# A change to a kernel

A Trainium2 kernel in raw Bass. Each change is traced through the code before it is run; then its result is given, and at the end why.

## The inputs

From the reference program:

~~~python
kernel_name = 'mk_seq_postln_d1_jaxref_r8_bf8921'
_drawn_inputs = setup_inputs
def setup_inputs(seed: int=0):
    np.random.seed(seed)
    _w = jnp.asarray
    def _L0_attn_setup():
        import jax, jax.numpy as jnp
        import numpy as np
        DIM = 128
        HEADS = 16
        DIM_HEAD = 64
        key = jax.random.key(seed)
        ks = jax.random.split(key, 6)
        inner = HEADS * DIM_HEAD
        s = lambda fan_in: 1.0 / np.sqrt(fan_in)
        return {'x': jax.random.normal(ks[0], (4, 512, DIM), dtype=jnp.float32), 'W_qkv': jax.random.normal(ks[1], (DIM, inner * 3), dtype=jnp.float32) * s(DIM), 'W_f': jax.random.normal(ks[2], (DIM_HEAD, DIM_HEAD), dtype=jnp.float32) * s(DIM_HEAD), 'b_f': jax.random.normal(ks[3], (DIM_HEAD,), dtype=jnp.float32) * 0.01, 'W_out': jax.random.normal(ks[4], (inner, DIM), dtype=jnp.float32) * s(inner), 'b_out': jax.random.normal(ks[5], (DIM,), dtype=jnp.float32) * 0.01}
    _L0_attn_in = _L0_attn_setup()
    def _L0_ffn_setup():
        import jax, jax.numpy as jnp
        import numpy as np
        NUM_EXPERTS = 8
        TOP_K = 2
        key = jax.random.key(seed)
        ks = jax.random.split(key, 6)
        B, S, D, F = (2, 256, 128, 512)
        E = NUM_EXPERTS
        sd = 1.0 / np.sqrt(D)
        sf = 1.0 / np.sqrt(F)
        return {'x': jax.random.normal(ks[0], (B, S, D), dtype=jnp.float32), 'gate_w': jax.random.normal(ks[1], (E, D), dtype=jnp.float32) * sd, 'w1': jax.random.uniform(ks[2], (F, E, D), dtype=jnp.float32, minval=-sd, maxval=sd), 'b1': jax.random.uniform(ks[3], (E, F), dtype=jnp.float32, minval=-sd, maxval=sd), 'w2': jax.random.uniform(ks[4], (D, E, F), dtype=jnp.float32, minval=-sf, maxval=sf), 'b2': jax.random.uniform(ks[5], (E, D), dtype=jnp.float32, minval=-sf, maxval=sf)}
    _L0_ffn_in = _L0_ffn_setup()
    _d = {'L0_attn_x': _L0_attn_in['x'], 'L0_attn_W_qkv': _L0_attn_in['W_qkv'], 'L0_attn_W_f': _L0_attn_in['W_f'], 'L0_attn_b_f': _L0_attn_in['b_f'], 'L0_attn_W_out': _L0_attn_in['W_out'], 'L0_attn_b_out': _L0_attn_in['b_out'], 'L0_ffn_gate_w': _L0_ffn_in['gate_w'], 'L0_ffn_w1': _L0_ffn_in['w1'], 'L0_ffn_b1': _L0_ffn_in['b1'], 'L0_ffn_w2': _L0_ffn_in['w2'], 'L0_ffn_b2': _L0_ffn_in['b2']}
    _x0 = _d['L0_attn_x']
    _d['L0_attn_x'] = jax.random.normal(jax.random.fold_in(jax.random.key(seed), 1), (8, 512, 128), dtype=_x0.dtype)
    del _x0
    return _d
def setup_inputs(seed=0):
    import zlib
    import numpy as np
    out = dict(_drawn_inputs(seed))
    spreads = {}
    factors = {'L0_attn_b_f': 8.0, 'L0_attn_b_out': 4.464, 'L0_ffn_b1': 7.025, 'L0_ffn_b2': 4.959}
    for name, (base, spread) in spreads.items():
        noise = np.random.default_rng([zlib.crc32(name.encode()), seed]).standard_normal(out[name].shape)
        drawn = base * np.exp(spread * noise) if base else spread * noise
        out[name] = jnp.asarray(drawn.astype(out[name].dtype))
    for name, factor in factors.items():
        out[name] = (out[name] * factor).astype(out[name].dtype)
    return out
~~~

## The kernel

This version passes the check below. Parts that the changes do not touch are left out, as marked.

~~~python
from contextlib import ExitStack
import numpy as np
import concourse.bass as bass
from concourse import mybir
ALU = mybir.AluOpType
ACT = mybir.ActivationFunctionType
AX_X = mybir.AxisListType.X
F32 = mybir.dt.float32
F32R = mybir.dt.float32r
BF16 = mybir.dt.bfloat16
I32 = mybir.dt.int32
U32 = mybir.dt.uint32
ds = bass.ds
P = 128
D = 128
B, S = 8, 512
N = B * S
TILES = S // P
# ... lines 19 to 21 left out
E, F = 8, 512
FC = F // P
TOPK = 2
PIECES = TILES * TOPK
BLK = 256
NBLK = (N * TOPK + E * (BLK - 1)) // BLK
REGION = N + BLK
SAFE = 6
EARLY = -(-(SAFE * S * TOPK - E * (BLK - 1)) // BLK)
LATE = NBLK - EARLY
ERAS = (4, SAFE, B - 1, B)
def whole(batches):
    return (batches * S * TOPK + E * (BLK - 1)) // BLK
NEEDS = [max(EARLY + E, whole(4)) if g < 4 else whole(6) if g < 6 else whole(g + 1) for g in range(B)]
# ... lines 36 to 41 stand in the diff
XS_ROWS = E * REGION + BLK
NOWHERE = E * REGION
# ... lines 44 to 49 left out
W_ROW = F + FC + FC * D + D
_C = {}
_at = 0
for _name, _n in (("ident", P), ("tri", P), ("ones", P), ("mask", CH * 32), ("iota", E), ("dest", B * TILES * TOPK),
                  ("first", E), ("block", NBLK), ("step", 16), ("turn", len(ERAS) * E), ("take", 2), ("spread", HD)):
# ... lines 55 to 58 left out
def shape_constants():
    c = np.zeros((P, C_COLS), np.float32)
    def put(name, value):
        lo, hi = _C[name]
        value = np.asarray(value, np.float32).reshape(-1, hi - lo)
        c[:len(value) if len(value) > 1 else P, lo:hi] = value
# ... lines 65 to 74 left out
    turn = np.where(np.arange(len(ERAS) * E) % E == E - 1, 1 - E, 1)
# ... lines 76 to 82 left out
def program(nc, x, xT, wqkvT, wf, bf, wout, bout, gwT, w12, consts, out):
    ctx = ExitStack()
    with ctx:
        def sb(name, shape, dt=F32):
            return ctx.enter_context(nc.sbuf_tensor(name, shape, dt))
        def pb(name, shape, dt=F32):
            return ctx.enter_context(nc.psum_tensor(name, shape, dt))
        def sem(name):
            return ctx.enter_context(nc.semaphore(name))
        xs = nc.dram_tensor("expert_rows", [XS_ROWS, ROW], F32, kind="Internal").ap()
        ys = nc.dram_tensor("expert_results", [TOPK * N, D], F32, kind="Internal").ap()
        cst = sb("cst", [P, _C["spread"][0]])
        def con(name, rows=P):
            lo, hi = _C[name]
            return cst[0:rows, lo:hi]
        x_raw = sb("x_raw", [P, B * TILES, D])
        xT_raw = sb("xT_raw", [P, N])
        x1 = sb("x1", [P, B * TILES, D])
        wq_hi, wq_lo = sb("wq_hi", [P, HD], F32R), sb("wq_lo", [P, HD], F32R)
        wk_hi, wk_lo = sb("wk_hi", [P, HD], F32R), sb("wk_lo", [P, HD], F32R)
        vo = sb("vo", [P, H * D])
        xT_hi, xT_lo = sb("xT_hi", [P, S], F32R), sb("xT_lo", [P, S], F32R)
        x_hi, x_lo = sb("x_hi", [P, TILES, D], F32R), sb("x_lo", [P, TILES, D], F32R)
        k_hi, k_lo = sb("k_hi", [P, TILES, HD], F32R), sb("k_lo", [P, TILES, HD], F32R)
        q_act = sb("q_act", [P, CH, S])
        gm = sb("gm", [P, HD])
        mixed = sb("mixed", [P, CH, D])
# ... lines 110 to 116 stand in the diff
        bf_col = sb("bf_col", [P, 1])
        bout_col = sb("bout_col", [P, 1])
# ... lines 119 to 123 left out
        rn = sb("rn", [P, 2, S])
# ... lines 125 to 134 left out
        tope = sb("tope", [P, TILES, 8])
        den = sb("den", [P, 2, TILES])
        topf = sb("topf", [P, TILES, TOPK])
        hot = sb("hot", [P, TILES, TOPK, E])
        hot_sum = sb("hot_sum", [P, TILES + 1, E], BF16)
# ... lines 140 to 146 stand in the diff
        upto = sb("upto", [1, 5, E])
        run = [sb(f"run{i}", [1, 16 + len(ERAS) * E]) for i in range(2)]
# ... lines 149 to 153 left out
        jump = sb("jump", [1, len(ERAS) * E])
        endi = sb("endi", [1, E], I32)
        tab = sb("tab", [1, 3, NBLK])
        tabi = sb("tabi", [1, 2, NBLK], I32)
        wqkvT_sb = q_act[:, :, :].rearrange("p c s -> p (c s)")[:, 0:3 * HD].rearrange("p (c d) -> p c d", d=D)
        q_space = q_act[:, :, :].rearrange("p c s -> p (c s)")
        spread_raw = q_space[:, 3 * HD:4 * HD].rearrange("p (c d) -> p c d", d=P)
        woutd = x1[:, 0:2 * CH, :].rearrange("p (c a) d -> p c a d", a=2)
# ... lines 162 to 170 stand in the diff
        xrow = [space[:, 2 * u * ROW:2 * (u + 1) * ROW].rearrange("p (c d) -> p c d", d=ROW)
                for space, fit in ((kT_space, 7), (rn_space, ROW_SLOTS - 7)) for u in range(fit)]
        w_raw = [xT_raw[:, u * W_ROW:(u + 1) * W_ROW] for u in range(3)] + [
            x_raw[:, :, :].rearrange("p c d -> p (c d)")[:, u * W_ROW:(u + 1) * W_ROW] for u in range(SLOTS - 3)]
        w2_raw = [w[:, F + FC:W_ROW - D].rearrange("p (c n) -> p c n", c=FC) for w in w_raw]
        b2_bc = [w[:, None, W_ROW - D:].broadcast_to([P, 2, D]) for w in w_raw]
        x1_space = x1[:, :, :].rearrange("p c d -> p (c d)")
        pair = [space[:, i * TILES * TOPK * D:(i + 1) * TILES * TOPK * D].rearrange("p (t k d) -> p t k d", k=TOPK, d=D)
                for space, i in ((x1_space, 0), (x1_space, 1), (x1_space, 2), (x1_space, 3), (qn_space, 0), (qn_space, 1), (x1_space, 0), (x1_space, 1))]
# ... lines 180 to 185 left out
        psO_z = psO[:, :].rearrange("p (t d) -> p t d", d=D)
# ... lines 187 to 189 left out
        psY2 = [bank[:, 0:2 * D].rearrange("p (t d) -> p t d", d=D) for bank in (psG[:, 1, :], psS)]
# ... lines 191 to 194 left out
        in_c, in_fold, in_x0, in_x, in_small = (sem(n) for n in ("in_c", "in_fold", "in_x0", "in_x", "in_small"))
        cleared, zero_ready, filled = (sem(n) for n in ("cleared", "zero_ready", "filled"))
        cast, fold_pe, fold_hi, fold_lo, mean_pe, gwc_ready = (
            sem(n) for n in ("cast", "fold_pe", "fold_hi", "fold_lo", "mean_pe", "gwc_ready"))
        xT_h, xT_l, x_h, x_l = (sem(n) for n in ("xT_h", "xT_l", "x_h", "x_l"))
        kT_pe, kT_done, kr_pe, k_h, k_l, q_pe, q_done, g_pe, g_done, m_pe, m_first, m_second = (
# ... lines 201 to 214 stand in the diff
        f_last = [sem(f"f_last{h}") for h in range(2)]
        N_STEPS, LN_STEPS, ST_STEPS, ROUTE_STEPS = 3, 12, 2 * TILES, 22
        TOP_AT, HOT_AT = 10, 13
        class Steps:
            def __init__(self, eng, which, done):
                self.eng, self.which, self.n = eng, which, done
            def __call__(self, ins):
                ins.then_inc(self.which, 1)
                self.n = self.n + 1
            def wait(self):
                self.eng.wait_ge(self.which, self.n)
        def wait_alone(eng, which, value):
            eng.wait_ge(which, value)
# ... lines 228 to 231 left out
        def _(sp):
            wqkv_v = wqkvT.rearrange("(c p) d -> p c d", p=P)
            sp.dma_start(wqkvT_sb[:, CH:2 * CH, :], wqkv_v[:, CH:2 * CH, :]).then_inc(in_fold, 16)
            sp.wait_ge(cleared, 1)
            for r in (0, DH):
                sp.dma_start(wfd[r:r + DH, r:r + DH], wf).then_inc(in_fold, 16)
            sp.dma_start(xT_raw[:, 0:S], xT[:, 0:S]).then_inc(in_x0, 16)
            sp.dma_start(wqkvT_sb[:, 0:CH, :], wqkv_v[:, 0:CH, :]).then_inc(in_fold_q, 16)
            x_v = x.rearrange("(t p) d -> p t d", p=P)
            sp.dma_start(wqkvT_sb[:, 2 * CH:, :], wqkv_v[:, 2 * CH:, :]).then_inc(in_fold_v, 16)
            sp.wait_ge(cleared, 2)
            wout_v = wout.rearrange("(c a p) n -> a p c n", a=2, p=DH)
            for a in range(2):
                sp.dma_start(woutd[DH * a:DH * a + DH, :, a, :], wout_v[a]).then_inc(in_fold_v, 16)
            sp.dma_start(x_raw[:, 0:TILES, :], x_v[:, 0:TILES, :]).then_inc(in_xr0, 16)
            sp.dma_start(spread_raw[:, :, :], consts[:, _C["spread"][0]:C_COLS].rearrange("p (c d) -> p c d", d=P)).then_inc(in_spread, 16)
            sp.dma_start(xT_raw[:, S:N], xT[:, S:]).then_inc(in_x, 16)
            sp.dma_start(x_raw[:, TILES:, :], x_v[:, TILES:, :]).then_inc(in_x, 16)
            sp.wait_ge(zero_ready, 2)
            sp.dma_start(xs[NOWHERE:NOWHERE + BLK, :].rearrange("(p f) c -> p f c", p=P), zeros[:, :, :]).then_inc(filled, 16)
            def load_weights(n):
                expert = sp.value_load(tabi[0:1, 0, n:n + 1], min_val=0, max_val=E - 1)
                sp.dma_start(w_raw[n % SLOTS], w12[ds(expert, 1), :, :].rearrange("a p n -> (a p) n")).then_inc(e_w[n % SLOTS], 16)
            def load_rows(n):
# ... lines 256 to 262 stand in the diff
            y_v = ys.rearrange("(p t k) d -> p t k d", p=P, k=TOPK)
            def fetch(g):
                wait_stored(NEEDS[g])
                if g >= 6:
                    sp.wait_ge(f_out[g - 6], 16)
                sp.dma_start(pair[g], y_v[:, g * TILES:(g + 1) * TILES, :, :]).then_inc(f_in[g], 16)
            def clear_end(ex):
                end = sp.value_load(endi[0:1, ex:ex + 1], min_val=ex * REGION, max_val=(ex + 1) * REGION - BLK)
                sp.dma_start(xs[ds(end, BLK), :].rearrange("(p f) c -> p (f c)", p=P),
                             zeros[:, :, :].rearrange("p f c -> p (f c)")).then_inc(padded, 16)
            def wait_stored(blocks_):
                for u in range(min(ROW_SLOTS, blocks_)):
                    sp.wait_ge(e_out[u], 32 * ((blocks_ - 1 - u) // ROW_SLOTS + 1))
            for n in range(SLOTS, NBLK):
                if 11 <= n < 15:
                    if n == 11:
                        sp.wait_ge(ends, 1)
                    for ex in (2 * (n - 11), 2 * (n - 11) + 1):
                        clear_end(ex)
                if n == EARLY:
                    sp.wait_ge(table, 4)
                    sp.wait_ge(filled, 16)
                    sp.wait_ge(padded, 16 * E)
                    for which in scattered_last:
                        sp.wait_ge(which, 16 * TILES * TOPK)
                if n >= ROW_SLOTS:
                    sp.wait_ge(e_out[n % ROW_SLOTS], 32 * (n // ROW_SLOTS))
                load_rows(n)
                sp.wait_ge(e_y, n - SLOTS + 1)
# ... lines 292 to 296 left out
            sp.wait_ge(f_out[1], 16)
            for h in range(2):
                at = slice((B - 1) * TILES + 2 * h, (B - 1) * TILES + 2 * h + 2)
                sp.dma_start(pair[B - 1][:, 2 * h:2 * h + 2, :, :], y_v[:, at, :, :]).then_inc(f_last[h], 16)
            sp.wait_ge(f_norm_dve, 2)
            sp.dma_start(out_v[:, B * TILES - 2:, :], pair[B - 1][:, 2:, 1, :]).then_inc(f_out[B - 1], 16)
            for g in range(B):
                sp.wait_ge(f_out[g], 16 if g < B - 1 else 32)
        @block.gpsimd
        def _(pool):
            pool.memset(wfd[:, :], 0.0).then_inc(cleared, 1)
            pool.memset(x1[:, 0:2 * CH, :], 0.0).then_inc(cleared, 1)
            def low(out_, full_, hi_):
                return pool.tensor_tensor(out_, full_, hi_.bitcast(F32), ALU.subtract)
            def scatter(o, pieces):
                if pieces[0] == 0:
                    pool.wait_ge(filled_rows, o + 1)
# ... lines 314 to 333 stand in the diff
            def store(n):
                pool.wait_ge(e_y, n + 1)
                u, r = n % SLOTS, n % ROW_SLOTS
# ... lines 337 to 345 stand in the diff
            mm = pe.matmul
            def three(outp, a_hi, a_lo, b_hi, b_lo, start=True, stop=True):
# ... lines 348 to 356 left out
            mm(psS[:, 0:E], con("ones"), gw[:, :], start=True, stop=True).then_inc(mean_pe, 1)
            pe.wait_ge(in_fold_q, 16)
            for c in range(CH):
                last = mm(psG[:, c // 4, c % 4 * P:(c % 4 + 1) * P], wqkvT_sb[:, c, :], wfd[:, :], start=True, stop=True)
# ... lines 361 to 367 stand in the diff
                        pe.wait_ge(fold_lo, 3)
                    last = mm((psO, psS, psG[:, 0, :], psG[:, 1, :])[cc // 2][:, cc % 2 * 256:(cc % 2 + 1) * 256],
# ... lines 370 to 372 left out
            def logits(p):
                pe.wait_ge(zT_done, p + 1)
                pe.wait_ge(route, ROUTE_STEPS * p)
                for j in range(TILES):
                    last = mm(psS_l[:, j, :], zT[:, j * P:(j + 1) * P], gwc[:, :], start=True, stop=True)
                last.then_inc(l_pe, 1)
                for j in range(TILES):
                    last = pe.transpose(psO_z[:, j, :], zT[:, j * P:(j + 1) * P], con("ident"))
                last.then_inc(z_pe, 1)
            def ranks(o):
                pe.wait_ge(route, ROUTE_STEPS * o + HOT_AT)
                mm(psS_c[:, :, :], tri_b[:, :], hot_sum[:, :, :], start=True, stop=False)
                for j in range(TILES):
                    last = mm(psS_c[:, j + 1:, :], ones_b[:, :], hot_sum[:, j:j + 1, :].broadcast_to([P, TILES - j, E]),
                              start=False, stop=j == TILES - 1)
                last.then_inc(c_pe, 1)
            def attention(b):
                cur, prev, old = b < B, 1 <= b <= B, b >= 2
# ... lines 391 to 423 left out
                def output(c):
                    if c == 0:
                        pe.wait_ge(m_first, b)
                        pe.wait_ge(x1_done, TILES * p)
# ... lines 428 to 449 left out
                def gram(h, tiles):
# ... lines 451 to 462 left out
                    if tiles[-1] == TILES - 1:
                        last.then_inc(g_pe, 1)
                def mix(half):
# ... lines 466 to 472 left out
                    last.then_inc(m_pe, 1)
# ... lines 474 to 508 left out
            def turn_rows(n):
# ... lines 510 to 514 left out
                for c in range(2):
                    last = pe.transpose(psX2[bank_of(n)][:, c * P:(c + 1) * P], xrow[n % ROW_SLOTS][:, c, 0:D], con("ident"))
                last.then_inc(e_T, 1)
# ... lines 518 to 536 left out
            for n in range(NBLK + 2):
# ... lines 538 to 540 left out
                    logits(B - 1)
                if 1 <= n <= NBLK:
# ... lines 543 to 549 stand in the diff
            def hi(out_, in_, func=ACT.Copy, **kw):
                return act.activation(out_, in_, func, **kw)
# ... lines 552 to 559 left out
            hi(xT_hi[:, :], xT_raw[:, 0:S]).then_inc(xT_h, 1)
            for i, (to, src) in enumerate(((wk_hi[:, 0:512], psA[:, 1, 0:512]), (wk_hi[:, 512:], psA[:, 1, 512:]),
                                           (wq_hi[:, :], psG[:, :, :].rearrange("p a s -> p (a s)")))):
                act.wait_ge(fold_pe, (1, 1, 2)[i])
                hi(to, src).then_inc(fold_hi, 1)
            def exponents(o):
# ... lines 566 to 577 stand in the diff
                    act.activation(x1[:, p * TILES + j, :], psO_z[:, j, :], ACT.Identity,
                                   bias=ln[:, 3, j:j + 1], scale=ln[:, 1, j:j + 1]).then_inc(x1_done, 1)
            def attention(b):
                cur, prev, old = b < B, 1 <= b <= B, b >= 2
                p, o = b - 1, b - 2
                def key(c):
# ... lines 584 to 588 left out
                    hi(kT[:, n % KT_SLOTS, :], bankA[c % 2], ACT.Relu, bias=bf_col[:, 0:1]).then_inc(kT_done, 1)
                def key_hi(c):
                    act.wait_ge(kr_pe, CH * b + c + 1)
                    if c == 0:
                        act.wait_ge(g_pe, 2 * b)
                    hi(k_hi[:, :, c * P:(c + 1) * P], bankA[2 + c % 2].rearrange("p (t d) -> p t d", d=P)).then_inc(k_h, 1)
                def query(c):
# ... lines 596 to 601 left out
                    hi(q_act[:, c, :], bankA[c % 4], ACT.Relu, bias=bf_col[:, 0:1]).then_inc(q_done, 1)
                if cur:
# ... lines 604 to 606 left out
                    act.wait_ge(g_pe, 2 * b)
                    hi(x_hi[:, :, :], x_raw[:, b * TILES:(b + 1) * TILES, :]).then_inc(x_h, 1)
                for c in range(CH):
                    if cur and c + 1 < CH:
                        key(c + 1)
                    if cur:
                        key_hi(c)
                    if old and c == 3:
                        exponents(o)
                    if old and c == 6:
                        fill(o)
                if cur:
                    for c in range(CH):
                        query(c)
                    if b == 0:
                        act.wait_ge(fold_pe, 5)
                        hi(vo[:, 1024:], psG[:, :, :].rearrange("p a s -> p (a s)")).then_inc(fold_hi, 1)
                if cur:
                    if prev:
                        first_norm(p)
                    if b + 1 < B:
                        if b == 0:
# ... lines 629 to 643 stand in the diff
            for b in range(B + 1):
                attention(b)
            act.activation(warm[:, 1:2], zeros[:, 0, 0:1], ACT.Gelu_apprx_tanh).then_inc(warmed, 1)
            def last_norm(g):
                act.wait_ge(f_ln, LN_STEPS * (1 if g < 4 else 2 if g < 6 else g - 3))
                some = TILES if g < B - 1 else 2
                for t in range(some):
                    i = g * TILES + t
                    act.activation(pair[g][:, t, 1, :], pair[g][:, t, 0, :], ACT.Identity,
                                   bias=ln[:, 3, i:i + 1], scale=ln[:, 1, i:i + 1]).then_inc(f_norm, 1)
# ... lines 654 to 664 left out
            for n in range(NBLK + 1):
                if n < NBLK:
                    act.wait_ge(e_T, n + 1)
                    if n >= 2:
                        act.wait_ge(e_up, FC * (n - 1))
                    v = n % 2
# ... lines 671 to 680 stand in the diff
            for g in range(3, B):
                last_norm(g)
        @block.vector
        def _(dve):
            def lo(out_, full_, hi_):
                return dve.tensor_tensor(out_, full_, hi_.bitcast(F32), ALU.subtract)
            def norm_steps(step, cols):
# ... lines 688 to 690 left out
                step(dve.tensor_scalar(y.bitcast(I32), v.bitcast(I32), -0.5, RSQRT_SEED, ALU.mult, ALU.add))
# ... lines 692 to 698 left out
                step.wait()
                step(dve.scalar_tensor_tensor(nb, mv[:, cols, 0], -1.0, y, ALU.mult, ALU.mult))
# ... lines 701 to 707 stand in the diff
            dve.wait_ge(cleared_row, 6)
            dve.wait_ge(in_c, 16)
            dve.tensor_copy(ones_b[:, :], con("ones")).then_inc(cast, 1)
            dve.tensor_copy(tri_b[:, :], con("tri")).then_inc(cast, 1)
            dve.tensor_copy(base[:, :], con("first")).then_inc(cast, 1)
# ... lines 713 to 719 left out
            dve.scalar_tensor_tensor(gwc[:, :], psS[:, 0:E], -1.0 / D, gw[:, :], ALU.mult, ALU.add).then_inc(gwc_ready, 1)
            first_ = con("first", 1)
# ... lines 722 to 724 left out
            def count(lo_, n):
                tb.wait()
                tb(dve.tensor_tensor(full[:, 0:n * E, :], hist[:, lo_:lo_ + n, :].rearrange("p r e -> p (r e)")[:, :, None].broadcast_to([1, n * E, 16]),
                                     con("step", 1)[:, None, :].broadcast_to([1, n * E, 16]), ALU.is_gt))
# ... lines 729 to 731 left out
            def running(pair, n, shifts):
                for i, by in enumerate(shifts):
                    old, new = pair[i % 2], pair[(i + 1) % 2]
                    tb(dve.tensor_tensor(new[:, 16:16 + n], old[:, 16:16 + n], old[:, 16 - by:16 - by + n], ALU.add))
                    tb.wait()
                return pair[len(shifts) % 2]
            def place_blocks(cum, n):
                eras = n // E
                tb(dve.scalar_tensor_tensor(at_row[:, 0:n].rearrange("p (a e) -> p a e", e=E), at_row[:, 0:n].rearrange("p (a e) -> p a e", e=E),
                                            float(BLK), first_[:, None, :].broadcast_to([1, eras, E]), ALU.mult, ALU.add))
                tb.wait()
# ... lines 743 to 754 stand in the diff
                tb(dve.tensor_reduce(tab[:, to, 0:n], scaled, AX_X, ALU.add))
                tb.wait()
            def write_table(lo_, n):
                tb(dve.scalar_tensor_tensor(tab[:, 2, 0:n], con("block", 1)[:, 0:n], float(BLK), tab[:, 1, 0:n], ALU.mult, ALU.add))
                tb.wait()
                dve.tensor_copy(tabi[:, 0, lo_:lo_ + n], tab[:, 0, 0:n]).then_inc(table, 1)
                dve.tensor_scalar(tabi[:, 1, lo_:lo_ + n], tab[:, 2, 0:n], at_row[:, 0:1], float(NOWHERE), ALU.add, ALU.min).then_inc(table, 1)
            def early_table(part):
                A, cum = run_e[0], run_e[0]
                if part == 0:
                    tb.wait()
                    tb(dve.tensor_scalar(hist[:, 0, :], hist[:, 2, :], -float(BLK - 1), None, ALU.add))
                    count(0, 3)
                    tb(dve.tensor_tensor(A[:, 16:16 + E], upto[:, 0, :], upto[:, 1, :], ALU.min))
                    tb.wait()
                    tb(dve.tensor_tensor(A[:, 16 + E:16 + 2 * E], upto[:, 0, :], A[:, 16:16 + E], ALU.subtract))
                if part == 1:
                    tb.wait()
                    running(run_e, 2 * E, (1, 2, 4, 8))
# ... lines 774 to 785 stand in the diff
                if part == 0:
                    count(3, 2)
                    tb(dve.tensor_scalar(taken[:, 1:], cum_e[:, 16:16 + 2 * E], float(EARLY), None, ALU.min))
                    tb(dve.tensor_tensor(run[0][:, 16 + E:16 + n], upto[:, 2:5, :].rearrange("p r e -> p (r e)"),
                                         upto[:, 1:4, :].rearrange("p r e -> p (r e)"), ALU.subtract))
                    tb(dve.tensor_copy(run[0][:, 16:16 + E], upto[:, 1, :]))
                    tb.wait()
                    tb(dve.tensor_tensor(share[:, :], taken[:, 1:], taken[:, 0:2 * E], ALU.subtract))
                    tb.wait()
                    tb(dve.tensor_tensor(run[0][:, 16:16 + 2 * E], run[0][:, 16:16 + 2 * E], share[:, :], ALU.subtract))
                if part == 1:
                    tb.wait()
                    cum = running(run, n, (1, 2, 4, 8, 16))
                    tb(dve.tensor_tensor(at_row[:, 0:E], share[:, 0:E], cum[:, 15:15 + E], ALU.subtract))
                    tb(dve.tensor_tensor(at_row[:, E:n], upto[:, 1:4, :].rearrange("p r e -> p (r e)"), cum[:, 15 + E:15 + n], ALU.subtract))
                    tb.wait()
                    tb(dve.tensor_tensor(at_row[:, E:2 * E], at_row[:, E:2 * E], share[:, E:], ALU.add))
# ... lines 803 to 813 stand in the diff
                    self.o, self.step = o, Steps(dve, route, ROUTE_STEPS * o + 1)
                def pick(self):
                    step = self.step
                    wait_alone(dve, step.which, step.n)
                    for j in range(TILES):
                        step(dve.max(top[:, j, :], logit[:, j, :]))
                    wait_alone(dve, step.which, step.n)
                    for j in range(TILES):
                        step(dve.max_index(topi[:, j, :], top[:, j, :], logit[:, j, :]))
                    step(dve.tensor_tensor(topd[:, :, :], top[:, :, :], top[:, :, 0:1].broadcast_to([P, TILES, 8]), ALU.subtract))
                def mark(self):
                    step = self.step
                    step.wait()
                    step(dve.tensor_copy(topf[:, :, :], topi[:, :, 0:TOPK]))
                    step.wait()
                    step(dve.tensor_tensor(hot[:, :, :, :].rearrange("p t k e -> p (t k) e"),
                                           con("iota")[:, None, :].broadcast_to([P, TILES * TOPK, E]),
                                           topf[:, :, :].rearrange("p t k -> p (t k)")[:, :, None].broadcast_to([P, TILES * TOPK, E]),
                                           ALU.is_equal))
                    step.wait()
                    step(dve.tensor_tensor(hot_sum[:, 0:TILES, :], hot[:, :, 0, :], hot[:, :, 1, :], ALU.add))
                def weigh(self):
                    step, o = self.step, self.o
                    dve.wait_ge(exp_done, o + 1)
                    step(dve.tensor_reduce(den[:, 0, :], tope[:, :, :], AX_X, ALU.add))
# ... lines 839 to 851 stand in the diff
                    dve.wait_ge(c_pe, o + 1)
                    step(dve.tensor_tensor(rank[:, :, :], psS_c[:, 0:TILES, :], base[:, None, :].broadcast_to([P, TILES, E]), ALU.add))
                    step.wait()
                    step(dve.tensor_tensor(base[:, :], base[:, :], psS_c[:, TILES, :], ALU.add))
                    step(dve.tensor_tensor(picked[:, :, :, :], hot[:, :, :, :],
                                           rank[:, :, None, :].broadcast_to([P, TILES, TOPK, E]), ALU.mult))
# ... lines 858 to 864 stand in the diff
                dve.wait_ge(z_pe, p + 1)
                st = Steps(dve, st_step, ST_STEPS * p)
                for j in range(TILES):
                    st(dve.bn_stats(stats[:, j, :], psO_z[:, j, :]))
                wait_alone(dve, st.which, st.n)
# ... lines 870 to 872 left out
            def scale_logits(p):
                norm_steps(Steps(dve, ln_step, LN_STEPS * p), slice(0, TILES))
                dve.wait_ge(ln_step, LN_STEPS * (p + 1))
                dve.wait_ge(l_pe, p + 1)
                dve.tensor_tensor(logit[:, :, :], psS_l, ln[:, 1, 0:TILES][:, :, None].broadcast_to([P, TILES, E]),
                                  ALU.mult).then_inc(route, 1)
            def attention(b):
                cur, prev, old = b < B, 1 <= b <= B, b >= 2
# ... lines 881 to 897 left out
                def mixed_second():
                    dve.wait_ge(m_pe, 2 * b + 2)
                    dve.wait_ge(o_pe, CH * b)
                    dve.tensor_copy(mixed[:, CH // 2:, :], bankA[3].rearrange("p (c d) -> p c d", d=D)).then_inc(m_second, 1)
                for c in range(CH):
                    if prev:
                        normalise(c)
                    if cur and c:
# ... lines 906 to 918 stand in the diff
                if b == 0:
                    dve.wait_ge(in_spread, 16)
# ... lines 921 to 929 left out
                if old:
                    router.place()
                if cur:
                    dve.wait_ge(ksum_done, CH // 2 * (b + 1))
# ... lines 934 to 942 stand in the diff
                    ns(dve.tensor_scalar(rn[:, 0, :], psG[:, 1, :], NORM_EPS, None, ALU.add))
                    ns.wait()
                    for h in range(2):
                        half = slice(h * S // 2, (h + 1) * S // 2)
                        ns(dve.reciprocal(rn[:, 1, half], rn[:, 0, half]))
# ... lines 948 to 953 stand in the diff
            def result(n):
                u, r = n % SLOTS, n % ROW_SLOTS
# ... lines 956 to 960 left out
                for c in range(2):
                    dve.scalar_tensor_tensor(yrow[u][:, c, :], yrow[u][:, c, :], xrow[r][:, c, D + 1:D + 2], xrow[r][:, c, 0:D],
                                             ALU.mult, ALU.add).then_inc((e_y1, e_y)[c], 1)
            def last_means(g, tiles, arrived):
# ... lines 965 to 971 left out
                wait_alone(dve, st.which, st.n)
# ... lines 973 to 977 left out
            last_router = Router(B - 1)
            for n in range(NBLK + 2):
                if n >= 2:
# ... lines 981 to 1000 stand in the diff
                    last_chain(*CHAIN_AT[n])
# ... lines 1002 to 1009 left out
def kernel(L0_attn_x, L0_attn_W_qkv, L0_attn_W_f, L0_attn_b_f, L0_attn_W_out, L0_attn_b_out,
# ... lines 1011 to 1015 left out
    x = np.asarray(L0_attn_x).reshape(N, D)
    w1 = np.transpose(np.asarray(L0_ffn_w1), (1, 2, 0))
    b1 = np.transpose(np.asarray(L0_ffn_b1).reshape(E, FC, P), (0, 2, 1))
    w2 = np.transpose(np.asarray(L0_ffn_w2).reshape(D, E, FC, P), (1, 3, 2, 0)).reshape(E, P, FC * D)
    b2 = np.broadcast_to(np.asarray(L0_ffn_b2)[:, None, :], (E, P, D))
    arrays = {
        "x": f(x), "xT": f(x.T), "wqkvT": f(np.asarray(L0_attn_W_qkv).T), "wf": f(L0_attn_W_f), "bf": f(L0_attn_b_f),
        "wout": f(L0_attn_W_out), "bout": f(L0_attn_b_out), "gwT": f(np.asarray(L0_ffn_gate_w).T),
        "w12": f(np.concatenate([w1, b1, w2, b2], axis=2)),
# ... lines 1025 to 1032 left out
~~~

## The check

Each version is built for the chip and then run in the instruction-level simulator with its race detector on. The run must end, and the outputs must be finite and agree with the reference within bounds. A version can fail by a data race, a semaphore race, a deadlock, NaN or inf, wrong values, a read of memory that it has not written, or a refusal by the build. The simulator fills memory that was never written with NaN and refuses most reads of bytes that still belong to an earlier tile.

## Change 1, to the kernel above

~~~diff
--- before.py
+++ after.py
@@ -36,6 +36,7 @@
 FETCH = {31: 0, 32: 1, 33: 2, 34: 3, 37: 4, 38: 5}
 STAT_AT = {31: 0, 32: 1, 33: 2, 35: 3, 37: 4, 38: 5, 40: 6}
 CHAIN_AT = {36: (0, 4), 39: (4, 6), 40: (6, 7)}
+PIECE_AT = {3: 0, 4: 1, 6: 2, 7: 3, 9: 4, 10: 5, 12: 6, 13: 7}
 NORM_AT = {37: 0, 38: 1, 39: 2}
 PAIRED = 8
 ROW = D + 4
@@ -110,7 +111,7 @@
         kT = sb("kT", [P, KT_SLOTS, S])
         ksum = sb("ksum", [P, CH])
         qn = sb("qn", [P, 4, S])
-        rows = sb("rows", [P, TILES, TOPK, ROW])
+        rows_2 = [sb(f"rows{i}", [P, TILES, TOPK, ROW]) for i in range(2)]
         zeros = sb("zeros", [P, BLK // P, ROW])
         warm = sb("warm", [P, 2])
         wfd = sb("wfd", [P, P])
@@ -140,7 +141,7 @@
         rank = sb("rank", [P, TILES, E])
         picked = sb("picked", [P, TILES, TOPK, E])
         posf = sb("posf", [P, TILES, TOPK])
-        pos = sb("pos", [P, TILES, TOPK], I32)
+        pos_2 = [sb(f"pos{i}", [P, TILES, TOPK], I32) for i in range(2)]
         base = sb("base", [P, E])
         hist = sb("hist", [1, 5, E])
         full = sb("full", [1, 3 * E, 16])
@@ -162,9 +163,8 @@
         zT = qn[:, 3, :]
         kT_space = kT[:, :, :].rearrange("p c s -> p (c s)")
         rn_space = rn[:, :, :].rearrange("p a s -> p (a s)")
-        past_e = [rn[0:1, a, :] for a in range(2)]
         qn_space = qn[:, :, :].rearrange("p a s -> p (a s)")
-        past_l = [qn_space[0:1, a * 704:(a + 1) * 704] for a in range(2)]
+        past = [qn_space[0:1, a * 704:(a + 1) * 704] for a in range(2)]
         rows_T = r_rest[:, :]
         hT = [q_space[:, v * FC * BLK:(v + 1) * FC * BLK].rearrange("p (c s) -> p c s", c=FC) for v in range(2)]
         yrow = [q_space[:, 2 * FC * BLK + 2 * u * D:2 * FC * BLK + 2 * (u + 1) * D].rearrange("p (c d) -> p c d", d=D) for u in range(SLOTS)]
@@ -201,14 +201,15 @@
             sem(n) for n in ("kT_pe", "kT_done", "kr_pe", "k_h", "k_l", "q_pe", "q_done", "g_pe", "g_done", "m_pe", "m_first", "m_second"))
         ksum_done, ks_done, n_pe, n_step, qn_done, o_pe, zT_done = (
             sem(n) for n in ("ksum_done", "ks_done", "n_pe", "n_step", "qn_done", "o_pe", "zT_done"))
-        z_pe, l_pe, c_pe, st_step, ln_step, x1_done, route, exp_done, scattered, table = (
-            sem(n) for n in ("z_pe", "l_pe", "c_pe", "st_step", "ln_step", "x1_done", "route", "exp_done", "scattered", "table"))
+        z_pe, l_pe, c_pe, st_step, ln_step, x1_done, route, exp_done, table = (
+            sem(n) for n in ("z_pe", "l_pe", "c_pe", "st_step", "ln_step", "x1_done", "route", "exp_done", "table"))
         e_x, e_w, e_out = ([sem(f"{n}{u}") for u in range(ROW_SLOTS)] for n in ("e_x", "e_w", "e_out"))
         e_T, e_Th, e_up, e_gelu, e_down, e_y0, e_y1, e_y = (
             sem(n) for n in ("e_T", "e_Th", "e_up", "e_gelu", "e_down", "e_y0", "e_y1", "e_y"))
         in_xr0, in_fold_q, in_fold_v, tab_step = (sem(n) for n in ("in_xr0", "in_fold_q", "in_fold_v", "tab_step"))
         r_h, r_l, bc_pe, in_spread, spread_ready = (sem(n) for n in ("r_h", "r_l", "bc_pe", "in_spread", "spread_ready"))
         warmed, ends, padded, filled_rows = sem("warmed"), sem("ends"), sem("padded"), sem("filled_rows")
+        scattered_2 = [sem(f"scattered_{i}") for i in range(2)]
         scattered_last, cleared_row = [sem(f"scattered{o}") for o in (B - 2, B - 1)], sem("cleared_row")
         f_in, f_out = ([sem(f"{n}{g}") for g in range(B)] for n in ("f_in", "f_out"))
         f_sum, f_stats, f_ln, f_norm, f_norm_dve = (sem(n) for n in ("f_sum", "f_stats", "f_ln", "f_norm", "f_norm_dve"))
@@ -256,7 +257,8 @@
                 first = sp.value_load(tabi[0:1, 1, n:n + 1], min_val=0, max_val=NOWHERE)
                 sp.dma_start(xrow[n % ROW_SLOTS], xs[ds(first, BLK), :].rearrange("(c p) d -> p c d", p=P)).then_inc(e_x[n % ROW_SLOTS], 16)
             sp.wait_ge(table, 2)
-            sp.wait_ge(scattered, 16 * TILES * TOPK * SAFE)
+            for which in scattered_2:
+                sp.wait_ge(which, 16 * TILES * TOPK * SAFE // 2)
             for n in range(SLOTS):
                 load_rows(n)
                 load_weights(n)
@@ -314,20 +316,21 @@
                     pool.wait_ge(route, ROUTE_STEPS * (o + 1))
                 for i in pieces:
                     j, k = i // TOPK, i % TOPK
-                    pool.indirect_dma_start(xs, bass.IndirectOffsetOnAxis(ap=pos[:, j, k:k + 1], axis=0),
-                                            rows[:, j, k, :], None).then_inc(scattered if o < SAFE else scattered_last[o - SAFE], 16)
+                    pool.indirect_dma_start(xs, bass.IndirectOffsetOnAxis(ap=pos_2[o % 2][:, j, k:k + 1], axis=0),
+                                            rows_2[o % 2][:, j, k, :], None).then_inc(scattered_2[o % 2] if o < SAFE else scattered_last[o - SAFE], 16)
             pool.wait_ge(xT_h, 1)
             low(xT_lo[:, :], xT_raw[:, 0:S], xT_hi[:, :]).then_inc(xT_l, 1)
             for b in range(B + 1):
                 if b < B:
                     pool.wait_ge(x_h, b + 1)
                     low(x_lo[:, :, :], x_raw[:, b * TILES:(b + 1) * TILES, :], x_hi[:, :, :]).then_inc(x_l, 1)
-                if b == B:
-                    pool.wait_ge(m_pe, 2 * B)
-                if b >= 3:
+                if 3 <= b < B:
                     scatter(b - 3, range(TILES, PIECES))
                 if b >= 2:
-                    scatter(b - 2, range(TILES if b < B else PIECES))
+                    scatter(b - 2, range(TILES))
+                if b == B - 1:
+                    pool.wait_ge(g_pe, 2 * b + 1)
+                    scatter(b - 2, range(TILES, PIECES))
                 if b + 1 < B:
                     pool.wait_ge(xT_h, b + 2)
                     low(xT_lo[:, :], xT_raw[:, (b + 1) * S:(b + 2) * S], xT_hi[:, :]).then_inc(xT_l, 1)
@@ -337,9 +340,12 @@
                 for c in range(2):
                     pool.indirect_dma_start(ys, bass.IndirectOffsetOnAxis(ap=xrow[r][:, c, D:D + 1].bitcast(I32), axis=0),
                                             yrow[u][:, c, :], None, bounds_check=TOPK * N - 1, oob_is_err=False).then_inc(e_out[r], 16)
+            for n in range(2):
+                pool.wait_ge(e_T, n + 1)
+                scatter(B - 2, (TILES + 2 * n, TILES + 2 * n + 1))
             for n in range(NBLK):
-                if 5 <= n < 5 + PIECES:
-                    scatter(B - 1, (n - 5,))
+                if n in PIECE_AT:
+                    scatter(B - 1, (PIECE_AT[n],))
                 store(n)
         @block.tensor
         def _(pe):
@@ -361,7 +367,7 @@
             last.then_inc(fold_pe, 1)
             def fold_values():
                 pe.wait_ge(in_fold_v, 48)
-                pe.wait_ge(cast, 5)
+                pe.wait_ge(cast, 6)
                 pe.wait_ge(gwc_ready, 1)
                 for cc in range(CH):
                     if cc == 4:
@@ -543,7 +549,7 @@
                     first_layer(n - 1)
                 if n >= 2:
                     second_layer(n - 2)
-                if n == 6:
+                if n == 4:
                     ranks(B - 1)
         @block.scalar
         def _(act):
@@ -566,12 +572,10 @@
                 act.wait_ge(route, ROUTE_STEPS * o + TOP_AT)
                 act.activation(tope[:, :, :], topd[:, :, :], ACT.Exp).then_inc(exp_done, 1)
             def fill(o):
-                if o == B - 1:
-                    act.wait_ge(scattered_last[0], 16 * TILES * TOPK)
-                else:
-                    act.wait_ge(scattered, 16 * TILES * TOPK * o)
+                if o >= 2:
+                    act.wait_ge(scattered_2[o % 2], 16 * TILES * TOPK * (o // 2))
                 act.wait_ge(x1_done, TILES * (o + 1))
-                hi(rows[:, :, :, 0:D], x1[:, o * TILES:(o + 1) * TILES, None, :].broadcast_to([P, TILES, TOPK, D]), scale=0.5).then_inc(filled_rows, 1)
+                hi(rows_2[o % 2][:, :, :, 0:D], x1[:, o * TILES:(o + 1) * TILES, None, :].broadcast_to([P, TILES, TOPK, D]), scale=0.5).then_inc(filled_rows, 1)
             def first_norm(p):
                 act.wait_ge(ln_step, LN_STEPS * (p + 1))
                 for j in range(TILES):
@@ -629,15 +633,17 @@
                             act.wait_ge(in_x, 32)
                         act.wait_ge(q_pe, CH * (b + 1))
                         hi(xT_hi[:, :], xT_raw[:, (b + 1) * S:(b + 2) * S]).then_inc(xT_h, 1)
-                    for h in range(2):
+                    def gram_copy(h):
                         act.wait_ge(g_pe, 2 * b + h + 1)
                         if h == 0:
                             act.wait_ge(m_pe, 2 * b)
                         hi(gm[:, h * 512:(h + 1) * 512], psG[:, h, :]).then_inc(g_done, 1)
+                    gram_copy(0)
                     act.wait_ge(n_step, N_STEPS * (b + 1))
                     act.wait_ge(r_l, b)
                     hi(r_hi[:, :], rn[:, 1, :]).then_inc(r_h, 1)
                     hi(r_rest[:, :], rn[:, 1, :], scale=con("take")[:, 1:2]).then_inc(r_h, 1)
+                    gram_copy(1)
                     act.wait_ge(m_pe, 2 * b + 1)
                     act.wait_ge(o_pe, CH * b)
                     hi(mixed[:, 0:CH // 2, :], bankA[2].rearrange("p (c d) -> p c d", d=D)).then_inc(m_first, 1)
@@ -671,10 +677,11 @@
                     hi(rows_T[:, v * BLK:(v + 1) * BLK], psX2[bank_of(n)], scale=2.0).then_inc(e_Th, 1)
                 if n >= 1:
                     gelu(n - 1)
+                if n == 1:
+                    first_norm(B - 1)
+                if n == 2:
+                    exponents(B - 1)
                 if n == 3:
-                    first_norm(B - 1)
-                if n == 4:
-                    exponents(B - 1)
                     fill(B - 1)
                 if n in NORM_AT:
                     last_norm(NORM_AT[n])
@@ -701,7 +708,8 @@
             dve.memset(zeros[:, :, :], 0.0).then_inc(zero_ready, 1)
             dve.wait_ge(zero_ready, 1)
             dve.memset(zeros[:, :, D:D + 1].bitcast(I32), 65535).then_inc(zero_ready, 1)
-            dve.memset(rows[:, :, :, :], 0.0).then_inc(cast, 1)
+            for rows_ in rows_2:
+                dve.memset(rows_[:, :, :, :], 0.0).then_inc(cast, 1)
             dve.memset(hot_sum[:, :, :], 0.0).then_inc(cast, 1)
             for t_ in (*run, *run_e, taken, jump):
                 dve.memset(t_[:, :], 0.0).then_inc(cleared_row, 1)
@@ -743,12 +751,12 @@
                 tb(dve.tensor_tensor(jump[:, 0:n - 1], at_row[:, 1:n], at_row[:, 0:n - 1], ALU.subtract))
                 if eras > 2:
                     tb(dve.tensor_scalar(jump[:, n - 1:n], at_row[:, n - 1:n], -1.0, float(NOWHERE), ALU.mult, ALU.add))
-            def gone(past, cum, n, k):
+            def gone(cum, n, k):
                 table_ = past[0][:, 0:n * k].rearrange("p (n k) -> p n k", k=k)
                 tb(dve.tensor_tensor(table_, cum[:, None, 16:16 + k].broadcast_to([1, n, k]),
                                      con("block", 1)[:, 0:n, None].broadcast_to([1, n, k]), ALU.is_le))
                 tb.wait()
-            def summed(past, to, by, n, k):
+            def summed(to, by, n, k):
                 table_, scaled = (past[i][:, 0:n * k].rearrange("p (n k) -> p n k", k=k) for i in range(2))
                 tb(dve.tensor_tensor(scaled, table_, by[:, None, 0:k].broadcast_to([1, n, k]), ALU.mult))
                 tb.wait()
@@ -774,12 +782,12 @@
                 if part == 2:
                     tb(dve.tensor_scalar(at_row[:, 0:E], cum[:, 15:15 + E], -1.0, None, ALU.mult))
                     tb(dve.tensor_tensor(at_row[:, E:2 * E], upto[:, 1, :], cum[:, 15 + E:15 + 2 * E], ALU.subtract))
-                    gone(past_e, cum, EARLY, 2 * E)
+                    gone(cum, EARLY, 2 * E)
                     place_blocks(cum, 2 * E)
                 if part == 3:
-                    summed(past_e, 0, con("turn", 1), EARLY, 2 * E)
+                    summed(0, con("turn", 1), EARLY, 2 * E)
                 if part == 4:
-                    summed(past_e, 1, jump, EARLY, 2 * E)
+                    summed(1, jump, EARLY, 2 * E)
                     write_table(0, EARLY)
             def late_table(part):
                 n, cum_e = len(ERAS) * E, run_e[0]
@@ -803,11 +811,11 @@
                     tb.wait()
                     place_blocks(cum, n)
                 if part == 2:
-                    gone(past_l, run[1], LATE, n)
+                    gone(run[1], LATE, n)
                 if part == 3:
-                    summed(past_l, 0, con("turn", 1), LATE, n)
+                    summed(0, con("turn", 1), LATE, n)
                 if part == 4:
-                    summed(past_l, 1, jump, LATE, n)
+                    summed(1, jump, LATE, n)
                     write_table(EARLY, LATE)
             class Router:
                 def __init__(self, o):
@@ -839,13 +847,11 @@
                     step.wait()
                     step(dve.reciprocal(den[:, 1, :], den[:, 0, :]))
                     step.wait()
-                    if o == B - 1:
-                        dve.wait_ge(scattered_last[0], 16 * TILES * TOPK)
-                    else:
-                        dve.wait_ge(scattered, 16 * TILES * TOPK * o)
-                    step(dve.tensor_tensor(rows[:, :, :, D + 1], tope[:, :, 0:TOPK],
+                    if o >= 2:
+                        dve.wait_ge(scattered_2[o % 2], 16 * TILES * TOPK * (o // 2))
+                    step(dve.tensor_tensor(rows_2[o % 2][:, :, :, D + 1], tope[:, :, 0:TOPK],
                                            den[:, 1, :][:, :, None].broadcast_to([P, TILES, TOPK]), ALU.mult))
-                    step(dve.tensor_copy(rows[:, :, :, D].bitcast(I32),
+                    step(dve.tensor_copy(rows_2[o % 2][:, :, :, D].bitcast(I32),
                                          con("dest")[:, o * TILES * TOPK:(o + 1) * TILES * TOPK].rearrange("p (t k) -> p t k", k=TOPK)))
                 def place(self):
                     step, o = self.step, self.o
@@ -858,7 +864,7 @@
                     step.wait()
                     step(dve.tensor_reduce(posf[:, :, :], picked[:, :, :, :], AX_X, ALU.add))
                     step.wait()
-                    step(dve.tensor_copy(pos[:, :, :], posf[:, :, :]))
+                    step(dve.tensor_copy(pos_2[o % 2][:, :, :], posf[:, :, :]))
                     if o + 1 in ERAS:
                         remember(1 + ERAS.index(o + 1))
             def means(p):
@@ -906,13 +912,11 @@
                         key_lo(c - 1)
                     if cur and c % 2:
                         column_sums(c // 2)
-                    if b == B and c < 5:
-                        early_table(c)
-                    if old and c == (1 if cur else 5):
+                    if old and c == 1:
                         router.pick()
-                    if old and c == (2 if cur else 6):
+                    if old and c == 2:
                         router.mark()
-                    if old and c == (5 if cur else 7):
+                    if old and c == 5:
                         router.weigh()
                 if cur:
                     key_lo(CH - 1)
@@ -934,9 +938,14 @@
                     dve.wait_ge(n_pe, b)
                     dve.tensor_tensor(ksd[:, :, :], con("mask").rearrange("p (c h) -> p c h", h=QUAD),
                                       ksum[:, :, None].broadcast_to([P, CH, QUAD]), ALU.mult).then_inc(ks_done, 1)
+                if b == B - 1:
+                    early_table(0)
+                    early_table(1)
                 if cur and prev:
                     means(p)
                     scale_logits(p)
+                if b == B - 1:
+                    early_table(2)
                 if cur:
                     dve.wait_ge(n_pe, b + 1)
                     ns = Steps(dve, n_step, N_STEPS * b)
@@ -948,6 +957,9 @@
                     dve.wait_ge(r_h, 2 * b + 2)
                     dve.scalar_tensor_tensor(r_hl[:, :], r_hi[:, :].bitcast(F32), con("take")[:, 0:1], r_rest[:, :],
                                              ALU.mult, ALU.add).then_inc(r_l, 1)
+                    if b == B - 1:
+                        early_table(3)
+                        early_table(4)
                     mixed_second()
             for b in range(B + 1):
                 attention(b)
@@ -981,20 +993,18 @@
                     result(n - 2)
                 if n == 0:
                     means(B - 1)
+                    scale_logits(B - 1)
                 if n == 1:
-                    scale_logits(B - 1)
-                if n == 2:
                     last_router.pick()
+                    last_router.mark()
                 if n == 3:
-                    last_router.mark()
-                if n == 5:
                     last_router.weigh()
-                if n == 6:
+                if n == 4:
                     last_router.place()
                     last_router.step.wait()
                     dve.tensor_copy(endi[:, :], base[0:1, :]).then_inc(ends, 1)
-                if 7 <= n < 12:
-                    late_table(n - 7)
+                if 5 <= n < 10:
+                    late_table(n - 5)
                 if n in STAT_AT:
                     last_means(STAT_AT[n], range(TILES), f_in[STAT_AT[n]])
                 if n in CHAIN_AT:
~~~

### Trace

1. The hunks, in order.
- `PIECE_AT`: pool trips for the batch-7 scatters.
- `rows` and `pos` become pairs indexed `o % 2`.
- `past_e` (in `rn`) and `past_l` (in `qn`) merge into `past` in `qn`.
- `scattered` becomes `scattered_2`; SP waits for both.
- Pool: scatter order, a `g_pe` wait replacing `m_pe`, and an `e_T` prelude before the stores.
- PE: `cast` 5 to 6; `ranks(B - 1)` from trip 6 to 4.
- ACT: `fill` waits, the `gram_copy` order, last-router work earlier.
- DVE: two memsets, `early_table` moved to b=7, router trips unified, the last router two trips earlier, `late_table` at 5..9.

2. Row pair and counts. Each batch issues 8 pieces of 16, so 128. `scattered_2[0]` receives o=0,2,4 and `[1]` o=1,3,5; each ends at 384. SP waits for `16*4*2*6//2` = 384. `fill(2)` waits for 128 (o=0), `fill(5)` for 256 (o=1,3), `fill(6)` and `fill(7)` for 384. Can a batch's own increments satisfy its wait? `scatter(o)` needs `filled_rows` o+1 and `route` 22(o+1), both after the `fill` and `weigh` waits, so the count cannot arrive early. Full multiples of 16 are awaited, which the Trainium skill's DMA page requires for landed data.

3. `place` writes `pos_2[o % 2]` without its own wait. `weigh` of the same o, earlier on DVE, has waited for the o-2 scatters, which read that buffer. Closed by `dve.wait_ge(scattered_2[o % 2], ...)`.

4. First writers. Both row buffers are zeroed by DVE; `cast` now counts rows0, rows1, hot_sum, ones_b, tri_b, base, which is 6, matching `pe.wait_ge(cast, 6)`. Columns D+2 and D+3, which the scatters also read, come from those memsets. ACT's first fill follows `x1_done`, behind `ln_step` and PE work following the cast wait.

5. Pool order. At b=7: `scatter(4, 4..7)`, `scatter(5, 0..3)`, wait `g_pe` 15, `scatter(5, 4..7)`. At b=8: `scatter(6, 0..3)`. After the loop: pieces 4,5 after `e_T` 1 and 6,7 after `e_T` 2. `PIECE_AT` names pieces 0..7 once each. Every batch is complete, and `scattered_last[0]` and `[1]` reach 128 each.

6. Does the early table have its inputs at b=7? `early_table` reads `hist[0..2]`. `remember(2)` is called by `place` of o=5, because `ERAS[1]` is 6; `router.place()` stands before `early_table(0)` at b=7. Part 0 starts with `tb.wait()`. Part 1 waits before `running`, and `gone` and `summed` wait between producer and consumer. `running` with four shifts ends in `run_e[0]`, which `late_table` uses.

7. Does `past` overlap a live `qn`? EARLY is ceil(4104/256)=17, so each table is 17*16=272 columns: 0..271 and 704..975. `zT` is at 1536 and above. PE reads of `qn` for p=6 must end before `early_table(2)`. `means(6)` precedes it and waits for `z_pe` 7; those transposes follow the output matmuls, since `zT` is made from them, and the tensor-engine page says matmuls complete in program order. `normalise` of b=8 rewrites `qn` on DVE after `summed` has closed with `tb.wait()`. The late tables take 22*32=704 columns each, ending at 1408, clear of `zT`.

8. SP may now start its loads during batch 7. `table` 2 arrives after DVE has waited for `n_pe` 8 and `r_h` 16. Do row loads hit live `kT`? Its visible DVE reader, the column sums, is awaited through `ksum_done`; the normaliser matmuls follow from those sums. The transposes of `kT` behind `kr_pe` feed key copies that ACT issues before the queries and before the `r_h` increments. That orders them before `table`.

9. Weight loads. W_ROW is 512+4+512+128=1156, three slots end at column 3468 of `xT_raw` or `x_raw`. Batch 7 starts at 3584, so its remaining reads are untouched. Batch 6 overlaps 3072..3467, but any residual read for p=6 feeds `zT`, and `z_pe` 7 was awaited before the table. Slots of `rn_space` begin at row slot 7, reached only after an `e_y` wait in the expert phase.

10. Early reads of `xs` against the later scatters: the 17 blocks hold rows of the first six batches, both scatter semaphores are awaited, and later batches get further ranks. No overlap.

11. ACT order. `gram_copy(1)` now comes after the `n_step` wait. `rn` is filled from `psG[:, 1, :]`, the bank of gram half 1. If PE needed the second `g_done` before the normaliser matmuls, ACT and PE would block each other. If PE issues the normaliser before half 1, the new order is sound. The PE lines that choose are left out, so nothing printed makes a cycle. The `m_pe` guard on overwriting `gm` still precedes both copies.

12. Last router. DVE trip 0 waits for `z_pe` 8 in `means`; `logits` increments `l_pe` before `z_pe`, so the moved `scale_logits` adds no wait that can stall. `pick` takes `route` to 154+10 and `mark` to 154+13, matching TOP_AT and HOT_AT. ACT `first_norm` at 1 and `exponents` at 2 follow; `weigh` at DVE trip 3 gets `exp_done` 8.

13. Cycle test. Pool stops before `store(3)` for `filled_rows` 8 and `route` 176. ACT fills at trip 3. PE ranks at the end of trip 4 after `second_layer(2)`; DVE trip 4 runs `result(2)` and `place`. None of these needs `store(3)`: SP's first loads fill the early slots before any store. The chain ends. `ends` and the late table also come earlier than SP trips 11 and 17.

14. PSUM. `psY2` uses `psS` for one of its two halves, and the rank sums are named `psS_c`. Moving `ranks` from 6 to 4 and `place` from 6 to 4 keeps parity with the second layer. The waits in `second_layer` and the definition of `psS_c` are left out. A guard keyed to one particular trip would now be stale, giving a bank race; the printed lines do not show one.

15. Space: 4,224 bytes per partition for the second rows buffer and 32 for `pos`; growth is small. The replacement operands keep dtype and partition start.

16. Weighing. Nothing printed yields a certain fault. The riskiest new access is SP's early load over `kT`, `xT_raw` and `x_raw`, closed by the `table` wait behind `n_pe`, `ksum_done` and `z_pe`. Two doubts remain in unseen PE lines: a deadlock over `psG[:, 1, :]`, and a race on `psS`. The forecast is a pass, with moderate confidence.

Verdict before the run: it passes the check (chance of passing: 66 in 100).

### Result

The version passed the check. It also gave the right result on a Trainium2 chip.

## Why change 1 passed

A near version failed with a semaphore race:

~~~text
SemaphoreRace: DVE (I-6477) waits for semaphore $145 scattered >= 128, which can be met by Pool (I-1463) (incremented it to 16), Pool (I-1466) (incremented it to 32), Pool (I-1469) (incremented it to 48), Pool (I-1472) (incremented it to 64), Pool (I-1479) (incremented it to 80), Pool (I-1482) (incremented it to 96), Pool (I-1485) (incremented it to 112), Pool (I-1488) (incremented it to 128) and also by Pool (I-1493) (incremented it to 144), Pool (I-1496) (incremented it to 160), Pool (I-1499) (incremented it to 176), Pool (I-1502) (incremented it to 192), Pool (I-1509) (incremented it to 208), Pool (I-1512) (incremented it to 224), Pool (I-1515) (incremented it to 240), Pool (I-1518) (incr [cut]
~~~

From that version to this one (the hunks that bear on the fault; 2 others are left out):

~~~diff
--- before.py
+++ after.py
@@ -210,4 +210,5 @@
         r_h, r_l, bc_pe, in_spread, spread_ready = (sem(n) for n in ("r_h", "r_l", "bc_pe", "in_spread", "spread_ready"))
         warmed, ends, padded, filled_rows = sem("warmed"), sem("ends"), sem("padded"), sem("filled_rows")
+        scattered_2 = [sem(f"scattered_{i}") for i in range(2)]
         scattered_last, cleared_row = [sem(f"scattered{o}") for o in (B - 2, B - 1)], sem("cleared_row")
         f_in, f_out = ([sem(f"{n}{g}") for g in range(B)] for n in ("f_in", "f_out"))
@@ -316,5 +318,5 @@
                     j, k = i // TOPK, i % TOPK
                     pool.indirect_dma_start(xs, bass.IndirectOffsetOnAxis(ap=pos_2[o % 2][:, j, k:k + 1], axis=0),
-                                            rows_2[o % 2][:, j, k, :], None).then_inc(scattered if o < SAFE else scattered_last[o - SAFE], 16)
+                                            rows_2[o % 2][:, j, k, :], None).then_inc(scattered_2[o % 2] if o < SAFE else scattered_last[o - SAFE], 16)
             pool.wait_ge(xT_h, 1)
             low(xT_lo[:, :], xT_raw[:, 0:S], xT_hi[:, :]).then_inc(xT_l, 1)
@@ -572,5 +574,5 @@
             def fill(o):
                 if o >= 2:
-                    act.wait_ge(scattered, 16 * TILES * TOPK * (o - 1))
+                    act.wait_ge(scattered_2[o % 2], 16 * TILES * TOPK * (o // 2))
                 act.wait_ge(x1_done, TILES * (o + 1))
                 hi(rows_2[o % 2][:, :, :, 0:D], x1[:, o * TILES:(o + 1) * TILES, None, :].broadcast_to([P, TILES, TOPK, D]), scale=0.5).then_inc(filled_rows, 1)
@@ -847,5 +849,5 @@
                     step.wait()
                     if o >= 2:
-                        dve.wait_ge(scattered, 16 * TILES * TOPK * (o - 1))
+                        dve.wait_ge(scattered_2[o % 2], 16 * TILES * TOPK * (o // 2))
                     step(dve.tensor_tensor(rows_2[o % 2][:, :, :, D + 1], tope[:, :, 0:TOPK],
                                            den[:, 1, :][:, :, None].broadcast_to([P, TILES, TOPK]), ALU.mult))
~~~

The easiest break is reuse of a `rows_2`/`pos_2` half. Batch o overwrites the buffer batch o-2 scattered from, while batch o-1's scatters may still be in flight. The right line is `dve.wait_ge(scattered_2[o % 2], 16 * TILES * TOPK * (o // 2))`, and its twin in `fill`.

For o=2 it waits for 128 on `scattered_2[0]`, which batch 1 never touches. Batch 2 cannot add to it, since its scatter waits for `filled_rows` 3 and `route` 66, both behind these waits. Only batch 0's eight increments can meet it.

The near version waited for `16 * TILES * TOPK * (o - 1)` on the single `scattered`. At o=2 that is 128, the message's value, and the message says Pool's increments to 144 and beyond, batch 1's pieces, could also meet it. The deciding rule is in the message and in the Trainium skill's DMA page: two DMAs in flight sharing a semaphore can let a wait pass before the earlier one has landed.

The kernel before the change shared one semaphore safely: with one buffer it waited, for o up to 6, for `16 * TILES * TOPK * o`, everything issued so far, and nothing later could be issued.

The trace in hindsight. The forecast was right. Step 2 decided it: it put batches of one parity on one semaphore, counted 128 per batch and 384 in all, and showed that a batch's own increments come after its waits. Step 3 extended this to `pos_2`. A detail of step 1 proves false: it moves the whole last router two trips earlier, but `last_router.pick()` goes from trip 2 to 1, one trip, while `mark`, `weigh` and `place` move two; nothing later rests on it. Steps 11 and 14 rested on left-out PE lines. The pass settles, for the simulator and its race detector, the doubt in step 11 about a deadlock over `psG[:, 1, :]` and the one in step 14 about a `psS` race. The reported chip run gave the right result. Step 16 named SP's early loads as riskiest, whereas the near version failed on the semaphore.

To carry over. When one staging buffer becomes two and the wait is relaxed from all earlier batches to batch o-2, check whether batch o-1's DMAs increment the same semaphore; if so, and if they are ordered neither after the wait nor after batch o-2's increments, the count no longer says which batch has landed.
